# A change to a kernel

A Trainium2 kernel in raw Bass. Each change is traced through the code before it is run; then its result is given, and at the end why.

## The inputs

From the reference program:

~~~python
kernel_name = 'mk_gnn_preln_d4_gnn_r8_937a58'
~~~

The reference program's inputs, by name, type and shape:

~~~text
x: float32 [6250, 128]
src: int32 [100000]
dst: int32 [100000]
edge_attr_3: float32 [100000, 3]
edge_attr_50: float32 [100000, 50]
edge_attr_64: float32 [100000, 64]
edge_weight: float32 [100000]
L0_gnn_W_lin: float32 [128, 128]
L0_gnn_b_lin: float32 [128]
L0_gnn_W_att: float32 [256, 4]
L0_gnn_b_att: float32 [4]
L1_gnn_Wdesc: float32 [128, 64]
L1_gnn_Wi: float32 [128, 128]
L1_gnn_bi: float32 [128]
L1_gnn_Wj: float32 [128, 128]
L1_gnn_bj: float32 [128]
L1_gnn_Wri1: float32 [3, 128, 128]
L1_gnn_bri1: float32 [3, 128]
L1_gnn_Wri2: float32 [3, 128, 128]
L1_gnn_bri2: float32 [3, 128]
L1_gnn_Wd: float32 [128, 128]
L1_gnn_bd: float32 [128]
L1_gnn_u: float32 [128]
L1_gnn_Wra1: float32 [2, 128, 128]
L1_gnn_bra1: float32 [2, 128]
L1_gnn_Wra2: float32 [2, 128, 128]
L1_gnn_bra2: float32 [2, 128]
L2_gnn_msg_w: float32 [256, 128]
L2_gnn_msg_b: float32 [128]
L2_gnn_msg_g: float32 [128]
L2_gnn_msg_beta: float32 [128]
L2_gnn_upd_w: float32 [256, 128]
L2_gnn_upd_b: float32 [128]
L2_gnn_upd_g: float32 [128]
L2_gnn_upd_beta: float32 [128]
L2_gnn_gate_w: float32 [128, 1]
L2_gnn_gate_b: float32 [1]
L3_gnn_mlp_w1: float32 [128, 50]
L3_gnn_mlp_b1: float32 [128]
L3_gnn_mlp_w2: float32 [128, 128]
L3_gnn_mlp_b2: float32 [128]
L3_gnn_lin1_w: float32 [128, 128]
L3_gnn_lin2_w: float32 [128, 128]
L3_gnn_lin2_b: float32 [128]
~~~

## The kernel

This version passes the check below. Parts that the changes do not touch are left out, as marked.

~~~python
from contextlib import ExitStack
import concourse.bass as bass
from concourse import mybir
ALU = mybir.AluOpType
ACT = mybir.ActivationFunctionType
F32 = mybir.dt.float32
BF16 = mybir.dt.bfloat16
I32 = mybir.dt.int32
AX = mybir.AxisListType.X
P = 128
N = 6250
E = 100000
NB = -(-N // P)
NP = NB * P
GT = 8
T = 784
EP = T * P
PAD_KEY = NP - 1
SLOTS = T + NB - 1
G = 4
STEPS = SLOTS // G
H = 128
HEADS = 4
A50, A64, A3 = 50, 64, 3
C64 = A50
CM = A50 + A64
NREC = CM + A3 + 1
W_DST, W_SRC, W_POS, W_SJ = NREC, NREC + 1, NREC + 2, NREC + 4
RING = 8
SPARE = 16
QUAD = 4
META = 8
# ... lines 33 to 38 left out
MATS = ["W_lin", "Wi", "Wj", "Wri1_0", "Wri1_1", "Wri1_2", "Wri2_0", "Wri2_1", "Wri2_2", "Wd", "Wra1_0", "Wra1_1",
        "Wra2_0", "Wra2_1", "msg_top", "msg_bottom", "upd_top", "upd_bottom", "lin1", "lin2", "mlp_w2", "mlp_w1",
        "Wdesc", "W_att"]
VECS = ["bi", "bri1_0", "bri1_1", "bri1_2", "bri2_0", "bri2_1", "bri2_2", "bd", "u", "bra1_0", "bra1_1", "bra2_0",
# ... lines 43 to 48 stand in the diff
        self.i, self.half, self.par, self.fourth, self.quad, self.ring = i, half, par, fourth, quad, ring
class Chain:
    def __init__(self, eng, sem):
        self.eng, self.sem = eng, sem
        self.done, self.loop, self.per = 0, None, 0
# ... lines 54 to 57 left out
    def wait(self, back=0):
        n = self.done - back
        if n <= 0:
            return
        self.eng.wait_ge(self.sem, n if self.loop is None else self.loop * self.per + n)
def run_steps(eng, chain, stages, n, unroll=2):
# ... lines 64 to 67 left out
    def one(r, k=None):
# ... lines 69 to 88 left out
        before = chain.done
        one(first + u)
        chain.per = chain.per + chain.done - before if u else chain.done - before
# ... lines 92 to 102 left out
def wait_step(eng, sem, st, back=0):
    v = st.i + (1 - back)
    if isinstance(v, int) and v <= 0:
        return
    eng.wait_ge(sem, v)
def take_waits(eng, tally):
    eng.sem_inc(tally, 1)
def wait_load(eng, sems, st, n):
    eng.wait_ge(sems[st.par], st.half * (16 * n) + 16 * n)
def wait_quad(eng, r, name, st, n):
    eng.wait_ge(r[f"{name}{st.quad}"], st.fourth * (16 * n) + 16 * n)
# ... lines 114 to 123 left out
def dram(kn, name, shape, dt=F32):
    return kn.nc.dram_tensor(name, shape, dt, kind="Internal").ap()
def phase(kn, name, build, psums=(), sbufs=(), sems=(), pairs=()):
# ... lines 127 to 150 left out
def setup(kn, ctx):
    nc = kn.nc
    def sb(name, shape, dt=F32):
        return ctx.enter_context(nc.sbuf_tensor(name, shape, dt))
    kn.X = sb("x_nodes", [P, NB, H])
    kn.ident = sb("ident", [P, P])
    kn.identb = sb("identb", [P, P], BF16)
    kn.ones = sb("ones", [P, P])
    kn.before = sb("before", [P, P])
    kn.beforeb = sb("beforeb", [P, P], BF16)
    kn.iota = sb("iota", [P, P])
    kn.iotab = sb("iotab", [P, P], BF16)
# ... lines 163 to 170 stand in the diff
    kn.local = sb("local", [P, 2, SLOTS])
    kn.tile_of = sb("tile_of", [P, SLOTS])
def node_buffers(kn, ctx):
    def sb(name, shape, dt=F32):
        return ctx.enter_context(kn.nc.sbuf_tensor(name, shape, dt))
    kn.place = sb("k_place", [P, SLOTS], I32)
    kn.src_of = sb("k_src_of", [P, SLOTS], I32)
    kn.dst_of = sb("k_dst_of", [P, SLOTS], I32)
    kn.wt = sb("k_wt", [P, SLOTS])
    kn.cut = sb("k_cut", [P, SLOTS])
    kn.W = sb("k_weights", [P, len(MATS), H])
    kn.V = sb("k_vectors", [P, len(VECS)])
    kn.R = sb("k_rows", [P, len(ROWS), H])
    kn.Hn = sb("h_nodes", [P, NB, H])
    kn.AC = sb("acc", [P, NB, H])
    kn.TB = sb("table", [P, NB, H])
    kn.MT = sb("spare", [P, NB, H])
def flat(kn, t):
    return t[:, :, :].rearrange("p b h -> p (b h)")
def constants(kn):
    ins = kn.ins
    def build(r):
        def gpsimd(e, ch):
# ... lines 194 to 196 left out
            ch(e.tensor_copy(kn.iota[:, :], r["ii"][:, :]))
            e.tensor_copy(kn.pcol[:, :], r["ip"][:, :]).then_inc(r["ready"], 1)
        def vector(e, ch):
# ... lines 200 to 205 stand in the diff
            ch(e.tensor_copy(kn.iotab[:, :], kn.iota[:, :]))
            ch(e.tensor_scalar(kn.ident[:, :], kn.iota[:, :], kn.pcol[:, 0:1], None, ALU.is_equal))
            ch(e.tensor_scalar(kn.before[:, :], kn.iota[:, :], kn.pcol[:, 0:1], None, ALU.is_gt))
# ... lines 209 to 212 left out
        def sync(e, ch):
            full = (N // P) * P
            e.dma_start(kn.X[:, 0:N // P, :], ins["x"][0:full, :].rearrange("(b p) h -> p b h", p=P)).then_inc(r["ld"], 16)
            e.dma_start(kn.X[0:N - full, N // P, :], ins["x"][full:N, :]).then_inc(r["ld"], 16)
            e.wait_ge(r["ld"], 32)
        def scalar(e, ch):
            pass
        return dict(gpsimd=gpsimd, vector=vector, sync=sync)
    def build0(r):
        def vector(e, ch):
            ch(e.memset(kn.X[:, NB - 1, :], 0.0))
            ch.wait()
        return dict(vector=vector)
    phase(kn, "clear", build0)
    phase(kn, "const", build, sbufs=[("ii", [P, P], I32), ("ip", [P, 1], I32)], sems=["ready", "ld"])
def split_keys(kn):
    kn.lo_rows = dram(kn, "lo_rows", (2, EP), BF16)
    kn.khi = kn.keys_ctx.enter_context(kn.nc.sbuf_tensor("khi", [P, 2, T], F32))
    kn.klo = kn.keys_ctx.enter_context(kn.nc.sbuf_tensor("klo", [P, 2, T], F32))
    kn.kin = kn.keys_ctx.enter_context(kn.nc.sbuf_tensor("kin", [P, 2, T], I32))
    kn.klob = kn.keys_ctx.enter_context(kn.nc.sbuf_tensor("klob", [P, 2, T], BF16))
    kn.khib = kn.keys_ctx.enter_context(kn.nc.sbuf_tensor("khib", [P, 2, T], BF16))
# ... lines 235 to 255 left out
        return dict(sync=sync, vector=vector)
    phase(kn, "keys", build, sbufs=[("lin", [P, 2, T], I32), ("linb", [P, 2, T], BF16), ("a", [P, 2, T], I32),
                                     ("b", [P, 2, T], I32), ("c", [P, 2, T], I32)], sems=["ld", "lo", "st"])
def one_hots(kn, e, r, st, what, at=None):
    at = st.par if at is None else at
    w = P if what == "lo" else NB
    src = kn.klob if what == "lo" else kn.khib
    tiles = src[:, :, bass.ds(st.i * GT, GT)]
    return e.tensor_tensor(r["oh" + what][:, at, :, :, :], tiles.unsqueeze(3).to_broadcast([P, 2, GT, w]),
                           kn.iotab[:, None, None, 0:w].to_broadcast([P, 2, GT, w]), ALU.is_equal)
# ... lines 266 to 269 left out
            def hot(st):
                wait_step(e, r["pe"], st, 2)
                one_hots(kn, e, r, st, "lo")
                one_hots(kn, e, r, st, "hi").then_inc(r["hot"], 1)
# ... lines 274 to 288 left out
        return dict(vector=vector, tensor=tensor)
# ... lines 290 to 305 left out
                        ins = e.matmul(r["tiles"][:, q, h, 0:half], kn.ones[:, :],
                                       r["lt"][:, q, c, h * half:(h + 1) * half], start=(c == 0), stop=(c == nt - 1))
# ... lines 308 to 349 left out
                    ch(e.tensor_copy(kn.slot_reg[64 * q:64 * q + 32, cols], r["tiles"][0:32, q, h, 0:half]))
# ... lines 351 to 353 left out
                ch(e.tensor_copy(kn.tile_of[:, h * half:(h + 1) * half], r["tiles"][:, 1, h, 0:half]))
# ... lines 355 to 359 left out
        return dict(tensor=tensor, gpsimd=gpsimd, vector=vector)
# ... lines 361 to 365 left out
               sems=["sums", "iota", "less", "counted"])
def sort(kn):
    n = T // GT
    rec_tiles = kn.ins["rec"].rearrange("(t p) c -> p t c", p=P)
    kn.sorted = dram(kn, "sorted_records", (EP, P))
# ... lines 371 to 383 left out
            ch(e.tensor_copy(r["before"][:, 1, :, :, GT], kn.start[:, :, :]))
# ... lines 385 to 391 left out
                e.tensor_scalar(r["ohT"][:, st.par, :, :], r["rows"][:, st.par, :, :], kn.pcol[:, 0:1], None,
                                ALU.is_equal).then_inc(r["hot"], 1)
# ... lines 394 to 405 left out
                ch(e.tensor_tensor_scan(r["before"][:, st.par, :, :, :].rearrange("p q k t -> p (q k t)"),
                                        r["keep"][:, :, :, :].rearrange("p q k t -> p (q k t)"),
                                        r["own"][:, st.par, :, :, :].rearrange("p q k t -> p (q k t)"),
                                        0.0, ALU.mult, ALU.add))
# ... lines 410 to 418 left out
                ch(e.tensor_copy(r["rec"][:, st.par, :, W_DST:W_SRC + 1].rearrange("p t q -> p q t"), tiles))
# ... lines 420 to 422 left out
                ch(e.tensor_copy(r["idx"][:, st.par, :], r["pos"][:, 0, :]))
                e.tensor_scalar(r["rec"][:, st.par, :, W_POS], r["pos"][:, 1, :], 0.0, None, ALU.add
                                ).then_inc(r["placed"], 1)
# ... lines 426 to 434 left out
            def load_records(st):
                wait_free(e, r["sent"], st, GT)
                e.dma_start(r["rec"][:, st.par, :, 0:NREC], rec_tiles[:, bass.ds(st.i * GT, GT), :]
                            ).then_inc(r["rec_ld"][st.par], 16)
# ... lines 439 to 484 left out
        return dict(sync=sync, vector=vector, scalar=scalar, tensor=tensor, gpsimd=gpsimd)
    phase(kn, "sort", build, psums=[("same", [P, 4, 4, P], F32), ("rank", [P, 2, GT, 64], F32), ("count", [P, 2, BANK], F32)],
               sbufs=[("rows", [P, 2, 2, GT * P], BF16), ("rec", [P, 2, GT, P], F32), ("ohlo", [P, 2, 2, GT, P], BF16),
# ... lines 488 to 491 left out
               sems=["cleared", "hot_part", "hot", "counted", "own_ok", "scanned", "same_done", "masked", "ranked", "placed"],
               pairs=["ld", "rec_ld", "sent"])
def slot_columns(kn):
# ... lines 495 to 498 left out
    def build(r):
        def sync(e, ch):
            for n, t in ((kn.W, kn.ins["mats"]), (kn.V, kn.ins["vecs"])):
                e.dma_start(n[tuple([slice(None)] * len(t.shape))], t).then_inc(r["wld"], 16)
            e.dma_start(kn.R[:, :, :].rearrange("p r h -> p (r h)"),
                        kn.ins["rows"].to_broadcast([P, len(ROWS) * H])).then_inc(r["wld"], 16)
            for c in range(T // chunk):
                e.dma_start(meta[:, c * chunk:(c + 1) * chunk, :], srt[:, c * chunk:(c + 1) * chunk, CM:CM + META]
# ... lines 507 to 512 stand in the diff
                tiles = slot_values(kn, e, kn.slot_regs["vector"], st, 0)
                for j in range(G):
                    ch(e.tensor_copy(r["m"][:, bass.ds((st.i * G + j) * META, META)],
# ... lines 516 to 518 left out
            e.wait_ge(r["other_half"], 1)
# ... lines 520 to 525 left out
            e.wait_ge(r["spare"], 1)
            ch(e.tensor_copy(dump[:, :], r["ispare"][:, :]))
            ch.wait()
            ch(e.scalar_tensor_tensor(a[:, :], kn.local[:, 0, :], 0.0, a[:, :], ALU.is_ge, ALU.mult))
            ch(e.tensor_tensor(b[:, :], m[:, :, 6], dump[:, :], ALU.subtract))
            ch.wait()
# ... lines 532 to 538 stand in the diff
        def scalar(e, ch):
            e.wait_ge(r["ld"], 16 * (T // chunk))
            def pick(st):
                tiles = slot_values(kn, e, kn.slot_regs["scalar"], st, 0, STEPS // 2)
                for j in range(G):
                    ch(e.activation(r["m"][:, bass.ds((st.i * G + j + SLOTS // 2) * META, META)],
                                    meta[:, bass.ds(tiles[j], 1), :].rearrange("p a c -> p (a c)"), ACT.Copy))
# ... lines 546 to 554 stand in the diff
    i = VECS.index(name)
    return kn.V[:, i:i + 1]
def row(kn, name):
    return kn.R[:, ROWS.index(name), :]
def block(kn, t, b):
    return flat(kn, t)[:, bass.ds(b * P, P)]
def layernorm(kn, name, src=None, dst=None, func=ACT.Relu):
    src, dst = src or kn.X, dst or kn.Hn
    def build(r):
        def vector(e, ch):
            def stats(st):
                ch(e.bn_stats(r["six"][:, bass.ds(st.i * 6, 6)], block(kn, src, st.i)))
# ... lines 567 to 571 left out
            mv = r["mv"][:, :].rearrange("p (b k) -> p b k", k=2)
            e.tensor_copy(r["var"][:, :], mv[:, :, 1]).then_inc(r["var_ok"], 1)
            e.wait_ge(r["std"], 1)
            ch(e.reciprocal(r["rstd"][:, :], r["var"][:, :]))
            ch.wait()
            e.scalar_tensor_tensor(r["shift"][:, :], mv[:, :, 0], -1.0, r["rstd"][:, :], ALU.mult, ALU.mult
                                   ).then_inc(r["scales"], 1)
        def scalar(e, ch):
# ... lines 580 to 582 left out
            def norm(st):
                ch(e.activation(block(kn, dst, st.i), block(kn, src, st.i), func,
                                bias=r["shift"][:, bass.ds(st.i, 1)], scale=r["rstd"][:, bass.ds(st.i, 1)]))
            run_steps(e, ch, [(norm, 0)], NB)
            ch.wait()
        return dict(vector=vector, scalar=scalar)
    phase(kn, name, build, sbufs=[("six", [P, 6 * NB], F32), ("mv", [P, 2 * NB], F32), ("var", [P, NB], F32),
                                   ("rstd", [P, NB], F32), ("shift", [P, NB], F32)],
               sems=["var_ok", "std", "scales"])
# ... lines 592 to 594 left out
            def turn(st):
                wait_step(e, r["fetched"], st)
                wait_step(e, r["hT_ok"], st, 2)
                e.transpose(r["pA"][:, st.par, 0:P], r["hb"][:, st.par, :], kn.ident[:, :]).then_inc(r["turned"], 1)
# ... lines 599 to 635 left out
                e.tensor_tensor(kn.sij[:, bass.ds(st.i * 2 * HEADS, 2 * HEADS)], r["pD"][:, st.par, 0:2 * HEADS],
                                row(kn, "b_att")[:, 0:2 * HEADS], ALU.add).then_inc(r["s_ok"], 1)
# ... lines 638 to 647 left out
            e.scalar_tensor_tensor(r["at"][:, :], r["none"][:, :], BIG, kn.start[:, 1, :], ALU.mult, ALU.add
                                   ).then_inc(r["rows_ok"], 1)
        def sync(e, ch):
            e.wait_ge(r["rows_ok"], 1)
            e.dma_start(kn.firsts.rearrange("(p c) k -> p (c k)", p=P), flat(kn, kn.MT)).then_inc(r["zeroed"], 16)
            e.wait_ge(r["zeroed"], 16)
# ... lines 654 to 660 left out
        return dict(tensor=tensor, scalar=scalar, vector=vector, sync=sync, gpsimd=gpsimd)
    kn.firsts = dram(kn, "firsts", (EP, 8))
# ... lines 663 to 668 left out
def hot_stage(kn, e, r, q, free, back=2, iota=None):
    iota = kn.iota if iota is None else iota
    def hot(st):
        wait_step(e, free, st, back)
        for j in range(G):
            ins = e.tensor_scalar(r["oh"][:, st.par, j, :], iota[:, :],
                                  kn.local[:, q, bass.ds(st.i * G + j, 1)], None, ALU.is_equal)
        ins.then_inc(r["hot"], 1)
# ... lines 677 to 684 left out
        e.activation(one_hot(st), one_hot(st), ACT.Relu, bias=kn.ones[:, 0:1], scale=-1.0).then_inc(r["hot"], 1)
    return hot
def turn_hot_stage(kn, e, r, banks=2, ident=None):
    ident = kn.ident if ident is None else ident
    def turn(st):
        wait_step(e, r["hot"], st)
        wait_step(e, r["ohT_ok"], st, banks)
        for j in range(G):
            ins = e.transpose(r["pT"][:, st.par % banks, j, :], r["oh"][:, st.par, j, :], ident[:, :])
        ins.then_inc(r["turned"], 1)
    return turn
def copy_hot_stage(kn, e, r, used, banks=2):
# ... lines 697 to 702 left out
def slot_values(kn, e, regs, st, which, first=0):
    e.load(regs, kn.slot_reg[which:which + 1, bass.ds(st.i * G + first * G, G)])
    return [e.snap(g, min_val=0, max_val=(T if which % 64 == 0 else NB) - 1) for g in regs]
# ... lines 706 to 714 left out
            ins = e.tensor_tensor(acc, acc, r["pR"][:, st.par, j, :], ALU.add)
# ... lines 716 to 879 left out
        def scalar(e, ch):
            e.wait_ge(r["diffs"], 1)
            ch(e.activation(d0, d0, ACT.Exp))
            ch(e.activation(d1, d1, ACT.Exp))
            e.activation(r["mm"][:, :], r["mm"][:, :], ACT.Exp).then_inc(r["exps"], 1)
# ... lines 885 to 935 left out
def idx_stage(kn, e, r, columns, sems, n=G):
    def idx(st):
        wait_free(e, r[sems], st, n)
        e.tensor_copy(r["idx"][:, st.par, :], columns[:, bass.ds(st.i * G, G)]).then_inc(r["idx_ok"], 1)
    return idx
# ... lines 941 to 970 left out
        def scalar(e, ch):
            def exp(st):
                wait_step(e, r["a_ok"], st)
                e.activation(r["a"][:, st.par, :, :], r["a"][:, st.par, :, :], ACT.Exp).then_inc(r["exp_ok"], 1)
            run_steps(e, ch, [(exp, 0)], STEPS)
# ... lines 976 to 1014 left out
        def sync(e, ch):
            for c in range(T // chunk):
                e.dma_start(m[:, c * chunk:(c + 1) * chunk, :], recs[:, c * chunk:(c + 1) * chunk, CM:CM + 6]
                            ).then_inc(r["ld"], 16)
            e.wait_ge(r["ld"], 16 * (T // chunk))
# ... lines 1020 to 1096 left out
        def scalar(e, ch):
            run_steps(e, ch, [(fetch_stage(kn, e, r, kn.Hn), 0)], NB)
        def tensor(e, ch):
            def turn(st):
                wait_step(e, r["fetched"], st)
                wait_step(e, r["copied"], st, 2)
                e.transpose(r["pA"][:, st.par, 0:P], r["hb"][:, st.par, :], kn.ident[:, :]).then_inc(r["turned"], 1)
            run_steps(e, ch, [(turn, 0)], NB)
# ... lines 1105 to 1116 left out
    def exp(st):
        wait(st)
        ch(e.activation(part(r, st), part(r, st), ACT.Exp))
    def log(st):
        e.activation(part(r, st), part(r, st), ACT.Ln, bias=kn.half1[:, 0:1], scale=0.5).then_inc(done, 1)
# ... lines 1122 to 1125 left out
    def minus_abs(st):
        e.scalar_tensor_tensor(part(r, st), sec(kn, src, st), -1.0, sec(kn, src, st), ALU.mult, ALU.min
                               ).then_inc(done, 1)
# ... lines 1129 to 1168 left out
        def scalar(e, ch):
            log_sections(kn, e, ch, r, lambda st: wait_step(e, r["n1"], st), r["log1"])
            if w1:
                log_sections(kn, e, ch, r, lambda st: wait_step(e, r["n2"], st), r["log2"])
        def tensor(e, ch):
            if w1:
                run_steps(e, ch, [(product_stage(kn, e, w1, kn.MT, r["ssp1"], r["n2"], r["p"], r["lin_ok"]), 0)], NSEC)
            run_steps(e, ch, [(product_stage(kn, e, w2, inner, r["ssp2" if w1 else "ssp1"], r["done"], r["q"],
                                             r["out_ok"]), 0)], NSEC)
# ... lines 1178 to 1188 left out
        def scalar(e, ch):
            log_sections(kn, e, ch, r, lambda st: wait_step(e, r["n1"], st), r["log1"])
            log_sections(kn, e, ch, r, lambda st: wait_step(e, r["n2"], st), r["log2"])
        def tensor(e, ch):
            run_steps(e, ch, [(product_stage(kn, e, "Wi", kn.MT, r["ssp1"], r["n2"], r["p"], r["lin_ok"]), 0)], NSEC)
# ... lines 1194 to 1198 left out
        def scalar(e, ch):
            run_steps(e, ch, [(fetch_stage(kn, e, r, kn.MT, used="lin_ok"), 0)], NB)
            e.wait_ge(r["n1"], NB)
            log_sections(kn, e, ch, r, lambda st: None, r["log1"])
# ... lines 1203 to 1239 left out
        def sync(e, ch):
            run_steps(e, ch, [(load_records(kn, e, r, C64, A64, r["rec_turned"]), 0)], STEPS)
# ... lines 1242 to 1293 left out
        def vector(e, ch):
            run_steps(e, ch, [(biased_stage(kn, e, ch, r, dst, b, r["n1"]), 0)], NSEC)
            run_steps(e, ch, [(ssp_stage(kn, e, r, dst, dst, r["log1"], r["ssp1"]), 0)], NSEC)
            e.wait_ge(r["ssp1"], NSEC)
        def scalar(e, ch):
            log_sections(kn, e, ch, r, lambda st: wait_step(e, r["n1"], st), r["log1"])
# ... lines 1300 to 1316 left out
        def scalar(e, ch):
            run_steps(e, ch, [(fetch_stage(kn, e, r, src), 0)], NB)
        def tensor(e, ch):
            def turn(st):
                wait_step(e, r["fetched"], st)
                wait_step(e, r["added"], st, 2)
                e.transpose(r["pA"][:, st.par, 0:P], r["hb"][:, st.par, :], kn.ident[:, :]).then_inc(r["turned"], 1)
            run_steps(e, ch, [(turn, 0)], NB)
# ... lines 1325 to 1339 left out
def tables(kn, name, w_table, w_rows=None, bias=None, rows=None, stored=None):
    def build(r):
        def tensor(e, ch):
            def turn(st):
                wait_step(e, r["fetched"], st)
                wait_step(e, r["hT_ok"], st, 2)
                e.transpose(r["pA"][:, st.par, 0:P], r["hb"][:, st.par, :], kn.ident[:, :]).then_inc(r["turned"], 1)
# ... lines 1347 to 1360 left out
        def vector(e, ch):
            def out(st):
# ... lines 1363 to 1366 left out
                e.tensor_copy(block(kn, kn.TB, st.i), r["pB"][:, st.par, 0:P]).then_inc(r["tab_ok"], 1)
            run_steps(e, ch, [(out, 0)], NB)
            e.wait_ge(r["tab_ok"], NB)
        def sync(e, ch):
            def store(st):
                wait_step(e, r["tab_ok"], st)
                e.dma_start(rows[bass.ds(st.i * P, P), :], r["a"][:, st.par, :]).then_inc(r["st"][st.par], 16)
# ... lines 1374 to 1376 left out
        def sync_table(e, ch):
            out = stored.rearrange("(b p) h -> p b h", p=P)
            for c in range(7):
                e.wait_ge(r["tab_ok"], 7 * (c + 1))
                e.dma_start(out[:, 7 * c:7 * (c + 1), :], kn.TB[:, 7 * c:7 * (c + 1), :]).then_inc(r["st"][0], 16)
            e.wait_ge(r["st"][0], 16 * 7)
        return dict(tensor=tensor, scalar=scalar, vector=vector, sync=sync if w_rows else sync_table)
# ... lines 1384 to 1480 stand in the diff
            ch(e.tensor_scalar(r["f"][:, :], kn.count[:, 0, :], 1e-8, None, ALU.add))
            ch(e.tensor_scalar(r["valid"][:, :], kn.count[:, 0, :], 0.0, None, ALU.is_gt))
            ch.wait()
# ... lines 1484 to 1487 left out
            def mean(st):
                wait_step(e, r["turned"], st, 2)
# ... lines 1490 to 1497 left out
        def tensor(e, ch):
            def turn(st):
# ... lines 1500 to 1503 left out
                e.transpose(r["pA"][:, st.par, P:2 * P], r["mb"][:, st.par, :], kn.ident[:, :]).then_inc(r["turned"], 1)
# ... lines 1505 to 1518 left out
    phase(kn, "l2u", build, psums=[(n, [P, 2, BANK], F32) for n in ("pA", "pC")],
               sbufs=[("hb", [P, 2, P], F32), ("mb", [P, 2, P], F32), ("T", [P, 2, 2 * P], F32), ("f", [P, NB], F32),
                      ("valid", [P, NB], F32)],
               sems=["fetched", "mean_ok", "turned", "T_ok", "lin_ok", "out_ok"])
def l2_close(kn):
    X, Hn, MT, AC = (t[:, :, :] for t in (kn.X, kn.Hn, kn.MT, kn.AC))
    def over(name):
        return row(kn, name).unsqueeze(1).to_broadcast([P, NB, H])
    def build(r):
        def vector(e, ch):
# ... lines 1529 to 1535 left out
            e.tensor_scalar(r["z"][:, :], r["z"][:, :], row(kn, "gate_b")[:, 0:1], None, ALU.add).then_inc(r["z_ok"], 1)
# ... lines 1537 to 1546 left out
        def scalar(e, ch):
            e.wait_ge(r["z_ok"], 1)
            e.activation(r["z"][:, :], r["z"][:, :], ACT.Exp, scale=-1.0).then_inc(r["exp_ok"], 1)
# ... lines 1550 to 1581 stand in the diff
                wait_step(e, r["hot"], st)
                wait_step(e, r["prod_ok"], st)
                wait_step(e, r["added"], st, 2)
                for j in range(G):
# ... lines 1586 to 1627 stand in the diff
                wait_step(e, r["summed"], st, 2)
                e.tensor_tensor(r["prod"][:, st.par, :, :], r["pW"][:, st.par, :, :],
                                row(kn, "mlp_b2").unsqueeze(1).to_broadcast([P, G, H]), ALU.add).then_inc(r["w_ok"], 1)
                wait_load(e, r["got"], st, G)
# ... lines 1632 to 1648 stand in the diff
        def sync(e, ch):
            full = (N // P) * P
            e.dma_start(kn.out[0:full, :].rearrange("(b p) h -> p b h", p=P), kn.X[:, 0:N // P, :]).then_inc(r["st"], 16)
            e.dma_start(kn.out[full:N, :], kn.X[0:N - full, N // P, :]).then_inc(r["st"], 16)
            e.wait_ge(r["st"], 32)
        return dict(sync=sync)
    phase(kn, "store", build, sems=["st"])
def layout(inp):
# ... lines 1657 to 1660 left out
    rec = np.zeros((EP, NREC), np.float32)
# ... lines 1662 to 1681 left out
            v[f"b{k}_{i}"] = f["L1_gnn_b" + k][i]
    att = f["L0_gnn_W_att"]
    m["W_att"] = np.concatenate([att[:H], att[H:]], axis=1)
# ... lines 1685 to 1690 stand in the diff
    for n in ("msg_b", "msg_g", "msg_beta", "upd_b", "upd_g", "upd_beta"):
        w[n] = f["L2_gnn_" + n]
    a["rows"] = np.zeros((1, len(ROWS) * H), np.float32)
# ... lines 1694 to 1696 left out
def build_program(nc, ins, out, upto="all", dump=None):
    kn = Buffers()
    kn.nc, kn.ins, kn.out = nc, ins, out
    kn.tally = nc.alloc_semaphore("tally")
    kn.slot_regs = {n: [e.alloc_register(f"slot{j}") for j in range(G)]
                    for n, e in (("vector", nc.vector), ("tensor", nc.tensor), ("scalar", nc.scalar), ("sync", nc.sync))}
    with ExitStack() as ctx:
        setup(kn, ctx)
        constants(kn)
        with ExitStack() as keys_ctx:
# ... lines 1707 to 1713 left out
                dump(kn, "start", kn.start[:, :, :]); dump(kn, "slot", kn.slot_reg[:, :]); return
            sort(kn)
            if upto == "sort":
# ... lines 1717 to 1722 stand in the diff
            l0_nodes(kn)
            l0_scores(kn)
            if upto == "l0s":
# ... lines 1726 to 1783 left out
~~~

## The check

Each version is built for the chip and then run in the instruction-level simulator with its race detector on. The run must end, and the outputs must be finite and agree with the reference within bounds. A version can fail by a data race, a semaphore race, a deadlock, NaN or inf, wrong values, a read of memory that it has not written, or a refusal by the build. The simulator fills memory that was never written with NaN and refuses most reads of bytes that still belong to an earlier tile. The race detector takes semaphore waits and drains, with what follows from them, as order. Queue order serves between TensorE's matmuls and transposes, except in the row-tile case below; on another engine it does not order a compute instruction's write after an earlier compute instruction's read, whatever the distance. It also counts as data races, when nothing orders them, two engines on one PSUM bank and 32-partition quadrant, reads included; two matmuls from different row tiles of one tiling mode into one bank and quadrant; and two Pool instructions in which different Q7 cores both read or both write the same 16 partitions, the cores being counted from each operand's start partition. A wait on an engine's compute instruction covers its earlier compute instructions. Most reads of SBUF or PSUM bytes last written under another tensor's name are refused, padding included.

## Change 1, to the kernel above

~~~diff
--- before.py
+++ after.py
@@ -43,6 +43,8 @@
         "bra2_1", "mlp_b1", "lin2_b"]
 ROWS = ["b_lin", "bj", "msg_b", "msg_g", "msg_beta", "upd_b", "upd_g", "upd_beta", "gate_w", "mlp_b2", "b_att", "gate_b"]
 BANK = 512
+LN2 = 0.6931471805599453
+CAP = 20.0
 assert SLOTS % (2 * G) == 0 and T % GT == 0 and NP % SEC == 0 and EP < BIG
 class Step:
     def __init__(self, i, half, par, fourth, quad, ring):
@@ -163,8 +165,10 @@
     kn.pcol = sb("pcol", [P, 1])
     kn.zero1 = sb("zero1", [P, 1])
     kn.half1 = sb("half1", [P, 1])
+    kn.cap1 = sb("cap1", [P, 1])
     kn.eps1 = sb("eps1", [P, 1])
     kn.hp1 = sb("half_pi", [P, 1])
+    kn.softcols = sb("softcols", [P, 2])
     kn.start = sb("start", [P, 2, NB])
     kn.count = sb("count", [P, 2, NB])
     kn.slot_reg = sb("slot_reg", [P, SLOTS], I32)
@@ -200,6 +204,7 @@
             ch(e.memset(kn.ones[:, :], 1.0))
             ch(e.memset(kn.zero1[:, :], 0.0))
             ch(e.memset(kn.half1[:, :], 0.5))
+            ch(e.memset(kn.cap1[:, :], CAP))
             ch(e.memset(kn.eps1[:, :], EPS))
             ch(e.memset(kn.hp1[:, :], 1.5707963267948966))
             e.wait_ge(r["ready"], 1)
@@ -507,6 +512,12 @@
                             ).then_inc(r["ld"], 16)
             e.wait_ge(r["ld"], 16 * (T // chunk))
             e.wait_ge(r["wld"], 48)
+            e.wait_ge(r["row_ok"], 1)
+            out = kn.dst_local.rearrange("(s p) -> s p", p=P)
+            e.dma_start(out[0:6 * P, :].rearrange("(c s) p -> s c p", s=P),
+                        r["lrow"][:, 0:6 * P].rearrange("s (c p) -> s c p", p=P)).then_inc(r["wld"], 16)
+            e.dma_start(out[6 * P:SLOTS, :], r["lrow"][0:SLOTS - 6 * P, 6 * P:7 * P]).then_inc(r["wld"], 16)
+            e.wait_ge(r["wld"], 80)
         def vector(e, ch):
             e.wait_ge(r["ld"], 16 * (T // chunk))
             def pick(st):
@@ -532,7 +543,18 @@
             ch(e.tensor_tensor(a[:, :], b[:, :], a[:, :], ALU.mult))
             ch.wait()
             ch(e.tensor_tensor(kn.place[:, :], a[:, :], dump[:, :], ALU.add))
-            ch.wait()
+            e.tensor_scalar(b[:, :], kn.local[:, 0, :], -1.0, 255.0, ALU.max, ALU.min).then_inc(r["clipped"], 1)
+            e.wait_ge(r["turned"], 1)
+            ch(e.tensor_copy(r["lrow"][:, 0:4 * P], r["pk"][:, 0, :]))
+            ch(e.tensor_copy(r["lrow"][:, 4 * P:6 * P], r["pk"][:, 1, 0:2 * P]))
+            e.tensor_copy(r["lrow"][0:SLOTS - 6 * P, 6 * P:7 * P], r["pk"][0:SLOTS - 6 * P, 1, 2 * P:3 * P]).then_inc(r["row_ok"], 1)
+            ch.wait()
+        def tensor(e, ch):
+            e.wait_ge(r["clipped"], 1)
+            for c in range(7):
+                n = min(P, SLOTS - c * P)
+                ins = e.transpose(r["pk"][0:n, c // 4, (c % 4) * P:(c % 4 + 1) * P], b[:, c * P:c * P + n], kn.ident[:, :])
+            ins.then_inc(r["turned"], 1)
         def gpsimd(e, ch):
             e.iota(r["ispare"][:, :], [[0, SLOTS // SPARE], [P, SPARE]], base=EP, channel_multiplier=1
                    ).then_inc(r["spare"], 1)
@@ -546,9 +568,11 @@
             run_steps(e, ch, [(pick, 0)], STEPS // 2)
             ch.wait()
             e.sem_inc(r["other_half"], 1)
-        return dict(sync=sync, vector=vector, scalar=scalar, gpsimd=gpsimd)
-    phase(kn, "slots", build, sbufs=[("m", [P, SLOTS * META], F32), ("ispare", [P, SLOTS], I32)],
-               sems=["ld", "wld", "other_half", "spare"])
+        return dict(sync=sync, vector=vector, scalar=scalar, gpsimd=gpsimd, tensor=tensor)
+    kn.dst_local = dram(kn, "dst_local", (SLOTS * P,), BF16)
+    phase(kn, "slots", build, psums=[("pk", [P, 2, BANK], F32)],
+               sbufs=[("lrow", [P, 7 * P], BF16), ("m", [P, SLOTS * META], F32), ("ispare", [P, SLOTS], I32)],
+               sems=["ld", "wld", "other_half", "spare", "clipped", "turned", "row_ok"])
 def mat(kn, name, rows=P):
     return kn.W[0:rows, MATS.index(name), :]
 def vec(kn, name):
@@ -1384,97 +1408,112 @@
     phase(kn, name, build, psums=[(n, [P, 2, BANK], F32) for n in ("pA", "pB", "pC")],
                sbufs=[(n, [P, 2, P], F32) for n in ("hb", "hT", "a")],
                sems=["fetched", "turned", "hT_ok", "lin_ok", "tab_ok"], pairs=["st"])
+def center(kn):
+    def build(r):
+        def vector(e, ch):
+            rows = (mat(kn, "msg_top"), mat(kn, "msg_bottom"), row(kn, "msg_b"))
+            for k, t in enumerate(rows):
+                ch(e.tensor_reduce(r["sum"][:, k:k + 1], t, AX, ALU.add))
+            ch.wait()
+            ch(e.tensor_scalar(r["sum"][:, :], r["sum"][:, :], 1.0 / H, None, ALU.mult))
+            ch.wait()
+            for k, t in enumerate(rows):
+                ch(e.tensor_scalar(t, t, r["sum"][:, k:k + 1], None, ALU.subtract))
+            ch(e.tensor_scalar(kn.softcols[:, 0:1], vec(kn, "mlp_b1"), -1.0, CAP, ALU.mult, ALU.add))
+            ch(e.tensor_scalar(kn.softcols[:, 1:2], vec(kn, "mlp_b1"), -LN2, None, ALU.add))
+            ch.wait()
+        return dict(vector=vector)
+    phase(kn, "center", build, sbufs=[("sum", [P, 3], F32)])
 def l2_edges(kn):
-    def one_hot(st, j):
-        return flat(kn, kn.MT)[:, bass.ds((st.ring * G + j) * P, P)]
-    def one_hots_of(st):
-        return flat(kn, kn.MT)[:, bass.ds(st.ring * G * P, G * P)].rearrange("p (j c) -> p j c", j=G)
-    def build(r):
+    def build(r):
+        def sync(e, ch):
+            def load(st):
+                wait_step(e, r["turned"], st, 4)
+                e.dma_start(r["lrow"][:, st.quad, :],
+                            kn.dst_local[None, bass.ds(st.i * (G * P), G * P)].to_broadcast([P, G * P])
+                            ).then_inc(r[f"ld{st.quad}"], 16)
+            run_steps(e, ch, [(load, 0)], STEPS, QUAD)
         def gpsimd(e, ch):
-            run_steps(e, ch, [(gather_stage(kn, e, r, kn.l2_rows, H, r["v_ok"]), 0)], STEPS, RING)
-        def tensor(e, ch):
-            def turn(st):
-                wait_step(e, r["hot"], st)
-                wait_step(e, r["ohT_ok"], st, 2)
-                for j in range(G):
-                    ins = e.transpose(r["pT"][:, st.par, j, :], one_hot(st, j), kn.ident[:, :])
-                ins.then_inc(r["turned"], 1)
+            run_steps(e, ch, [(gather_stage(kn, e, r, kn.l2_rows, H, r["v_ok"]), 0)], STEPS, QUAD)
+        def tensor(e, ch):
             def v(st):
                 blocks = slot_values(kn, e, kn.slot_regs["tensor"], st, 32)
                 wait_load(e, r["got"], st, G)
-                wait_step(e, r["normed"], st, 4)
+                wait_step(e, r["scaled"], st, 4)
                 e.matmul(r["pV"][:, st.quad, :, :].rearrange("p j c -> p (j c)"), kn.ident[:, :],
                          r["rows"][:, st.quad, :, :].rearrange("p j c -> p (j c)"), start=True, stop=False,
                          skip_group_check=True)
-                wait_step(e, r["ohT_ok"], st)
+                wait_step(e, r["turned"], st)
                 for j in range(G):
                     ins = e.matmul(r["pV"][:, st.quad, j, :], r["ohT"][:, st.par, j, :], block(kn, kn.TB, blocks[j]),
                                    start=False, stop=(j == G - 1), skip_group_check=True)
                 ins.then_inc(r["v_ok"], 1)
             def add(st):
                 wait_step(e, r["z_ok"], st)
+                wait_step(e, r["hot"], st)
                 wait_step(e, r["added"], st, 2)
                 for j in range(G):
-                    ins = e.matmul(r["pR"][:, st.par, j, :], one_hot(st, j), r["z"][:, st.quad, j, :],
+                    ins = e.matmul(r["pR"][:, st.par, j, :], r["oh"][:, st.quad, j, :], r["z"][:, st.quad, j, :],
                                    start=True, stop=True)
                 ins.then_inc(r["summed"], 1)
-            run_steps(e, ch, [(turn, 1), (v, 2), (add, 6)], STEPS, RING)
-        def scalar(e, ch):
-            def root(st):
-                wait_step(e, r["stats"], st)
-                e.activation(r["std"][:, st.par, :], r["mv"][:, st.par, :, 1], ACT.Sqrt, bias=kn.eps1[:, 0:1]
-                             ).then_inc(r["std_ok"], 1)
-            def norm(st):
-                wait_step(e, r["scales"], st)
+            run_steps(e, ch, [(add, 6), (v, 2)], STEPS, QUAD)
+        def scalar(e, ch):
+            def square(st):
+                wait_step(e, r["v_ok"], st)
+                wait_step(e, r["std_ok"], st, 2)
+                for j in range(G):
+                    ch(e.activation(r["sq"][:, j, :], r["pV"][:, st.quad, j, :], ACT.Square, scale=H ** -0.5,
+                                    accum_out=r["var"][:, st.par, j:j + 1]))
+                ch.wait()
+                e.activation(r["std"][:, st.par, :], r["var"][:, st.par, :], ACT.Sqrt, bias=kn.eps1[:, 0:1]
+                             ).then_inc(r["squared"], 1)
+            def relu(st):
+                wait_step(e, r["affine"], st)
+                e.activation(r["z"][:, st.quad, :, :], r["z"][:, st.quad, :, :], ACT.Relu).then_inc(r["z_ok"], 1)
+            run_steps(e, ch, [(relu, 5), (square, 3)], STEPS, QUAD)
+        def vector(e, ch):
+            def turned(st):
+                wait_quad(e, r, "ld", st, 1)
+                wait_step(e, r["v_ok"], st, 2)
+                e.tensor_scalar(r["ohT"][:, st.par, :, :].rearrange("p j c -> p (j c)"), r["lrow"][:, st.quad, :],
+                                kn.pcol[:, 0:1], None, ALU.is_equal).then_inc(r["turned"], 1)
+            def std(st):
+                wait_step(e, r["squared"], st)
+                wait_step(e, r["scaled"], st, 2)
+                e.reciprocal(r["rstd"][:, st.par, :], r["std"][:, st.par, :]).then_inc(r["std_ok"], 1)
+            def affine(st):
+                wait_step(e, r["std_ok"], st)
                 wait_step(e, r["summed"], st, 4)
                 for j in range(G):
-                    ins = e.activation(r["z"][:, st.quad, j, :], r["pV"][:, st.quad, j, :], ACT.Identity,
-                                       bias=r["shift"][:, st.par, j:j + 1], scale=r["rstd"][:, st.par, j:j + 1])
-                ins.then_inc(r["normed"], 1)
-            hot = scalar_hot_stage(kn, e, ch, r, 0, one_hots_of, r["summed"], RING)
-            run_steps(e, ch, [(root, 3), (norm, 4), (copy_hot_stage(kn, e, r, r["v_ok"]), 1), (hot, 0)], STEPS, RING)
-        def vector(e, ch):
-            def stats(st):
-                wait_step(e, r["v_ok"], st)
-                wait_step(e, r["normed"], st, 2)
-                ch.wait()
-                for j in range(G):
-                    ch(e.bn_stats(r["six"][:, st.par, j, :], r["pV"][:, st.quad, j, :]))
-                ch.wait()
-                take_waits(e, kn.tally)
-                for j in range(G):
-                    ins = e.bn_aggr(r["mv"][:, st.par, j, :], r["six"][:, st.par, j, :])
+                    ins = e.scalar_tensor_tensor(r["z"][:, st.quad, j, :], r["pV"][:, st.quad, j, :],
+                                                 r["rstd"][:, st.par, j:j + 1], row(kn, "msg_g"), ALU.mult, ALU.mult)
                     if j < G - 1:
                         ch(ins)
-                ins.then_inc(r["stats"], 1)
-            def scales(st):
-                wait_step(e, r["std_ok"], st)
-                wait_step(e, r["normed"], st, 2)
-                ch(e.reciprocal(r["rstd"][:, st.par, :], r["std"][:, st.par, :]))
-                ch.wait()
-                e.scalar_tensor_tensor(r["shift"][:, st.par, :], r["mv"][:, st.par, :, 0], -1.0, r["rstd"][:, st.par, :],
-                                       ALU.mult, ALU.mult).then_inc(r["scales"], 1)
-            def act(st):
-                wait_step(e, r["normed"], st)
+                ins.then_inc(r["scaled"], 1)
+                ch.wait()
+                wait_step(e, r["scaled"], st)
                 z = r["z"][:, st.quad, :, :]
-                ch(e.tensor_tensor(z, z, row(kn, "msg_g").unsqueeze(1).to_broadcast([P, G, H]), ALU.mult))
-                ch.wait()
-                ch(e.tensor_tensor(z, z, row(kn, "msg_beta").unsqueeze(1).to_broadcast([P, G, H]), ALU.add))
-                ch.wait()
+                e.tensor_tensor(z, z, row(kn, "msg_beta").unsqueeze(1).to_broadcast([P, G, H]), ALU.add
+                                ).then_inc(r["affine"], 1)
+            def hot(st):
+                wait_step(e, r["summed"], st, 4)
                 for j in range(G):
-                    ins = e.tensor_scalar(r["z"][:, st.quad, j, :], r["z"][:, st.quad, j, :], 0.0,
-                                          kn.wt[:, bass.ds(st.i * G + j, 1)], ALU.max, ALU.mult)
-                ins.then_inc(r["z_ok"], 1)
-            run_steps(e, ch, [(scales, 4), (stats, 3), (act, 5), (idx_stage(kn, e, r, kn.src_of, "got"), 0),
-                              (add_stage(kn, e, ch, r, 0), 7)], STEPS, RING)
+                    ins = e.tensor_scalar(r["oh"][:, st.quad, j, :], kn.iota[:, :],
+                                          kn.local[:, 0, bass.ds(st.i * G + j, 1)],
+                                          kn.wt[:, bass.ds(st.i * G + j, 1)], ALU.is_equal, ALU.mult)
+                    if j < G - 1:
+                        ch(ins)
+                ins.then_inc(r["hot"], 1)
+            run_steps(e, ch, [(add_stage(kn, e, ch, r, 0), 7), (std, 4), (hot, 4), (affine, 4),
+                              (idx_stage(kn, e, r, kn.src_of, "got"), 0), (turned, 1)], STEPS, QUAD)
             e.wait_ge(r["added"], STEPS)
-        return dict(gpsimd=gpsimd, tensor=tensor, scalar=scalar, vector=vector)
-    phase(kn, "l2e", build, psums=[("pT", [P, 2, G, P], F32), ("pV", [P, 4, G, P], F32), ("pR", [P, 2, G, P], F32)],
-               sbufs=[("rows", [P, 4, G, H], F32), ("ohT", [P, 2, G, P], F32),
-                      ("z", [P, 4, G, H], F32), ("six", [P, 2, G, 6], F32), ("mv", [P, 2, G, 2], F32),
-                      ("std", [P, 2, G], F32), ("rstd", [P, 2, G], F32), ("shift", [P, 2, G], F32), ("idx", [P, 2, G], I32)],
-               sems=["idx_ok", "hot", "turned", "ohT_ok", "v_ok", "stats", "std_ok", "scales", "normed", "z_ok",
-                     "summed", "added"], pairs=["got"])
+        return dict(sync=sync, gpsimd=gpsimd, tensor=tensor, scalar=scalar, vector=vector)
+    phase(kn, "l2e", build, psums=[("pV", [P, 4, G, P], F32), ("pR", [P, 2, G, P], F32)],
+               sbufs=[("rows", [P, 4, G, H], F32), ("lrow", [P, 4, G * P], BF16), ("ohT", [P, 2, G, P], F32),
+                      ("oh", [P, 4, G, P], F32), ("z", [P, 4, G, H], F32), ("sq", [P, G, H], F32),
+                      ("var", [P, 2, G], F32), ("std", [P, 2, G], F32), ("rstd", [P, 2, G], F32), ("idx", [P, 2, G], I32)],
+               sems=["idx_ok", "turned", "v_ok", "squared", "std_ok", "scaled", "affine", "z_ok", "hot", "summed", "added"]
+               + [f"ld{j}" for j in range(4)], pairs=["got"])
 def l2_update(kn):
     def build(r):
         def vector(e, ch):
@@ -1550,32 +1589,43 @@
         return dict(vector=vector, scalar=scalar)
     phase(kn, "l2c", build, sbufs=[("z", [P, NB], F32), ("g", [P, NB], F32)], sems=["z_ok", "exp_ok"])
 def l3_edges(kn):
-    ring = lambda t, st: flat(kn, t)[:, bass.ds(st.ring * G * P, G * P)]
-    hidden, logs = kn.TB, kn.MT
+    wide = 64
     def build(r):
         def sync(e, ch):
-            run_steps(e, ch, [(load_records(kn, e, r, 0, A50, r["rec_turned"]), 0)], STEPS)
+            def load(st):
+                tiles = slot_values(kn, e, kn.slot_regs["sync"], st, 64)
+                wait_step(e, r["rec_turned"], st, 2)
+                for j in range(G):
+                    e.dma_start(r["rec"][:, st.par, j, 0:A50], kn.by_src_rec[bass.ds(tiles[j] * P, P), 0:A50]
+                                ).then_inc(r["ld"][st.par], 16)
+            e.wait_ge(r["cleared"], 1)
+            run_steps(e, ch, [(load, 0)], STEPS)
         def gpsimd(e, ch):
-            run_steps(e, ch, [(gather_stage(kn, e, r, kn.l3_rows, H, r["prod_ok"]), 0)], STEPS, RING)
+            run_steps(e, ch, [(gather_stage(kn, e, r, kn.l3_rows, H, r["prod_ok"]), 0)], STEPS, QUAD)
         def tensor(e, ch):
             def turn_rec(st):
                 wait_load(e, r["ld"], st, G)
-                wait_step(e, r["dT_ok"], st, 1)
+                wait_step(e, r["dT_ok"], st, 2)
                 take_waits(e, kn.tally)
-                for j in range(G):
-                    ins = e.transpose(r["pD"][0:A50, j, :], r["rec"][:, st.par, j, :], kn.ident[:, :])
+                for u in range(2):
+                    ins = e.transpose(r["pD"][:, st.par, u, :],
+                                      r["rec"][:, st.par, 2 * u:2 * u + 2, :].rearrange("p j c -> p (j c)"),
+                                      kn.ident[:, :])
                 ins.then_inc(r["rec_turned"], 1)
             def hid(st):
                 wait_step(e, r["dT_ok"], st)
-                wait_step(e, r["y_ok"], st, 2)
-                e.matmul(r["pH"][:, st.par, :], mat(kn, "mlp_w1", A50),
-                         r["dT"][0:A50, st.par, :, :].rearrange("p j c -> p (j c)"), start=True, stop=True
-                         ).then_inc(r["h_done"], 1)
-            def mults(st):
+                wait_step(e, r["s_ok"], st, 2)
+                for h in range(2):
+                    at = slice(h * wide, h * wide + A50)
+                    ins = e.matmul(r["pH"][:, st.par, h * 2 * P:(h + 1) * 2 * P], kn.W[at, MATS.index("mlp_w1"), :],
+                                   r["dT"][at, st.par, :, :].rearrange("p u c -> p (u c)"), start=True, stop=True)
+                ins.then_inc(r["h_done"], 1)
+            def filt(st):
                 wait_step(e, r["s_ok"], st)
                 wait_step(e, r["w_ok"], st, 2)
                 for j in range(G):
-                    ins = e.matmul(r["pW"][:, st.par, j, :], ring(hidden, st)[:, j * P:(j + 1) * P], mat(kn, "mlp_w2"),
+                    at = (j % 2) * 2 + j // 2
+                    ins = e.matmul(r["pW"][:, st.par, j, :], r["s"][:, st.par, at * P:(at + 1) * P], mat(kn, "mlp_w2"),
                                    start=True, stop=True)
                 ins.then_inc(r["w_done"], 1)
             def add(st):
@@ -1586,42 +1636,37 @@
                     ins = e.matmul(r["pR"][:, st.par, j, :], r["prod"][:, st.par, j, :], r["oh"][:, st.par, j, :],
                                    start=True, stop=True)
                 ins.then_inc(r["summed"], 1)
-            run_steps(e, ch, [(turn_rec, 0), (hid, 1), (mults, 6), (add, 7)], STEPS, RING)
-        def scalar(e, ch):
+            run_steps(e, ch, [(add, 5), (filt, 3), (hid, 1), (turn_rec, 0)], STEPS)
+        def scalar(e, ch):
+            e.preload_act_table_set("natural_log_exp_and_others")
             def copy_rec(st):
                 wait_step(e, r["rec_turned"], st)
                 wait_step(e, r["h_done"], st, 2)
-                e.activation(r["dT"][0:A50, st.par, :, :], r["pD"][0:A50, :, :], ACT.Copy).then_inc(r["dT_ok"], 1)
-            def y(st):
+                e.activation(r["dT"][:, st.par, :, :], r["pD"][:, st.par, :, :], ACT.Copy).then_inc(r["dT_ok"], 1)
+            def soft(st):
                 wait_step(e, r["h_done"], st)
-                wait_step(e, r["w_done"], st, RING)
-                e.activation(ring(hidden, st), r["pH"][:, st.par, :], ACT.Identity, bias=vec(kn, "mlp_b1")
-                             ).then_inc(r["y_ok"], 1)
-            def exp(st):
-                wait_step(e, r["n_ok"], st)
-                e.activation(ring(logs, st), ring(logs, st), ACT.Exp).then_inc(r["e_ok"], 1)
-            def log(sts):
-                for st in sts:
-                    wait_step(e, r["e_ok"], st)
-                    e.activation(ring(logs, st), ring(logs, st), ACT.Ln, bias=kn.half1[:, 0:1], scale=0.5
-                                 ).then_inc(r["l_ok"], 1)
-            run_steps(e, ch, [(copy_rec, 0), (y, 1), (exp, 1), (log, QUAD, QUAD)], STEPS, RING)
-        def vector(e, ch):
-            def minus_abs(st):
-                wait_step(e, r["y_ok"], st)
-                wait_step(e, r["s_ok"], st, RING)
-                e.scalar_tensor_tensor(ring(logs, st), ring(hidden, st), -1.0, ring(hidden, st), ALU.mult, ALU.min
-                                       ).then_inc(r["n_ok"], 1)
+                wait_step(e, r["s_ok"], st, 2)
+                t = r["soft"][:, st.par, :]
+                ch(e.activation(t, r["pH"][:, st.par, :], ACT.Relu, bias=kn.softcols[:, 0:1], scale=-1.0))
+                ch.wait()
+                ch(e.activation(t, t, ACT.Exp, bias=kn.cap1[:, 0:1], scale=-1.0))
+                ch.wait()
+                e.activation(t, t, ACT.Ln, bias=kn.half1[:, 0:1], scale=0.5).then_inc(r["log_ok"], 1)
+            run_steps(e, ch, [(soft, 1), (copy_rec, 0)], STEPS)
+        def vector(e, ch):
             def ssp(st):
-                wait_step(e, r["l_ok"], st)
-                e.scalar_tensor_tensor(ring(hidden, st), ring(hidden, st), 0.0, ring(logs, st), ALU.max, ALU.add
-                                       ).then_inc(r["s_ok"], 1)
+                wait_step(e, r["log_ok"], st)
+                wait_step(e, r["w_done"], st, 2)
+                e.scalar_tensor_tensor(r["s"][:, st.par, :], r["pH"][:, st.par, :], kn.softcols[:, 1:2],
+                                       r["soft"][:, st.par, :], ALU.add, ALU.max).then_inc(r["s_ok"], 1)
             def hot(st):
                 wait_step(e, r["summed"], st, 2)
                 for j in range(G):
                     ins = e.tensor_scalar(r["oh"][:, st.par, j, :], kn.iota[:, :],
                                           kn.local[:, 1, bass.ds(st.i * G + j, 1)],
                                           kn.cut[:, bass.ds(st.i * G + j, 1)], ALU.is_equal, ALU.mult)
+                    if j < G - 1:
+                        ch(ins)
                 ins.then_inc(r["hot"], 1)
             def prod(st):
                 wait_step(e, r["w_done"], st)
@@ -1632,17 +1677,19 @@
                 wait_step(e, r["w_ok"], st)
                 e.tensor_tensor(r["prod"][:, st.par, :, :], r["prod"][:, st.par, :, :], r["rows"][:, st.quad, :, :],
                                 ALU.mult).then_inc(r["prod_ok"], 1)
+            e.memset(r["rec"][:, :, :, :], 0.0).then_inc(r["cleared"], 1)
             ch(e.memset(kn.AC[:, :, :], 0.0))
             ch.wait()
-            run_steps(e, ch, [(minus_abs, 1), (ssp, 5), (idx_stage(kn, e, r, kn.dst_of, "got"), 4), (hot, 6), (prod, 7),
-                              (add_stage(kn, e, ch, r, 1), 8)], STEPS, RING)
+            run_steps(e, ch, [(add_stage(kn, e, ch, r, 1), 6), (hot, 4), (prod, 4),
+                              (idx_stage(kn, e, r, kn.dst_of, "got"), 0), (ssp, 2)], STEPS, QUAD)
             e.wait_ge(r["added"], STEPS)
         return dict(sync=sync, tensor=tensor, scalar=scalar, vector=vector, gpsimd=gpsimd)
-    phase(kn, "l3e", build, psums=[("pD", [P, G, P], F32), ("pH", [P, 2, BANK], F32), ("pW", [P, 2, G, P], F32),
+    phase(kn, "l3e", build, psums=[("pD", [P, 2, 2, P], F32), ("pH", [P, 2, BANK], F32), ("pW", [P, 2, G, P], F32),
                                     ("pR", [P, 2, G, P], F32)],
-               sbufs=[("rec", [P, 2, G, A50], F32), ("oh", [P, 2, G, P], F32), ("rows", [P, 4, G, H], F32),
-                      ("dT", [A50, 2, G, P], F32), ("prod", [P, 2, G, P], F32), ("idx", [P, 2, G], I32)],
-               sems=["hot", "rec_turned", "dT_ok", "h_done", "y_ok", "n_ok", "e_ok", "l_ok", "s_ok",
+               sbufs=[("rec", [P, 2, G, wide], F32), ("oh", [P, 2, G, P], F32), ("rows", [P, 4, G, H], F32),
+                      ("dT", [P, 2, 2, P], F32), ("prod", [P, 2, G, P], F32), ("soft", [P, 2, BANK], F32),
+                      ("s", [P, 2, BANK], F32), ("idx", [P, 2, G], I32)],
+               sems=["cleared", "hot", "rec_turned", "dT_ok", "h_done", "log_ok", "s_ok",
                      "w_done", "w_ok", "prod_ok", "idx_ok", "summed", "added"], pairs=["ld", "got"])
 def store(kn):
     def build(r):
@@ -1685,6 +1732,8 @@
     a["mats"] = np.zeros((P, len(MATS), H), np.float32)
     for i, n in enumerate(MATS):
         a["mats"][:m[n].shape[0], i, :m[n].shape[1]] = m[n]
+        if n == "mlp_w1":
+            a["mats"][64:64 + A50, i, :] = m[n]
     a["vecs"] = np.ascontiguousarray(np.stack([v[n] for n in VECS], axis=1))
     w = {"b_lin": f["L0_gnn_b_lin"], "bj": f["L1_gnn_bj"], "mlp_b2": f["L3_gnn_mlp_b2"], "b_att": f["L0_gnn_b_att"],
          "gate_w": f["L2_gnn_gate_w"][:, 0], "gate_b": f["L2_gnn_gate_b"]}
@@ -1717,6 +1766,7 @@
                 dump(kn, "srt", kn.sorted); return
         node_buffers(kn, ctx)
         slot_columns(kn)
+        center(kn)
         with ExitStack() as l0:
             kn.sij = l0.enter_context(nc.sbuf_tensor("sij", [P, NB * 2 * HEADS], F32))
             layernorm(kn, "ln0")
~~~

### Trace

1. Hunks in order.
- Constants `LN2`, `CAP`.
- `setup`: SBUF columns `cap1`, `softcols`.
- `constants`: memset of `cap1`.
- `slot_columns` sync: two stores `lrow` to DRAM `dst_local` on `wld`, final wait 80.
- `slot_columns` vector and tensor: clip into `b`, seven transposes into PSUM `pk`, three copies into `lrow`; a `ch.wait()` moves down; semaphores `clipped`, `turned`, `row_ok`.
- `center`: new phase, rewrites `msg_top`, `msg_bottom`, `msg_b`, fills `softcols`.
- `l2_edges`: rewritten; `lrow`, `ohT`, `oh`, `sq`, `var`; unroll `QUAD`.
- `l3_edges`: rewritten; `rec` 64 wide, `pD` [P,2,2,P], `hid` split into two matmuls into `pH`, `soft`, `s`.
- `layout`: second copy of `mlp_w1` at rows 64 to 113.
- `build_program`: calls `center`.

2. Slots, the clip. SLOTS = 784 + 49 − 1 = 832, STEPS = 208. The vector queue now reads:
`ch(e.tensor_tensor(a, b, a, mult))`, `ch.wait()`, `ch(e.tensor_tensor(kn.place, a, dump, add))`, then `e.tensor_scalar(b, kn.local[:, 0, :], ...)`.
Is `b` overwritten while still read? Its last reader is the multiply, and `ch.wait()` stands between the two. The neighbouring add reads `a` and `dump`. The definitions of `b` and `dump` are left out; the printed `tensor_tensor(b, m[..6], dump, subtract)` uses them as two separate buffers. The trailing `ch.wait()` still covers `place`.

3. Slots, transposes. c = 0..3 fill `pk` bank 0, columns 0 to 511; c = 4, 5 fill bank 1, columns 0 to 255; c = 6 has n = 832 − 768 = 64 and writes partitions 0 to 63, columns 256 to 383. The three copies read exactly these ranges, after `turned` ≥ 1, which hangs on the last transpose. `row_ok` hangs on the last copy and covers the earlier two. The stores read `lrow[:, 0:768]` and `lrow[0:64, 768:896]`, all written. `wld`: 48 is waited before two more DMAs are issued, and 48 + 32 = 80. Values −1 to 255 are exact in bf16.

4. `center`. Three reduces, wait, scale, wait, three in-place subtractions on separate regions, two column writes. `softcols` is written here, before `l3e` reads it; `cap1` is written in `constants`. The ordering between phases lies in `phase`, whose body is left out. Centering each row of the weights and the bias makes the output mean zero, which fits the dropped `shift`.

5. `l2_edges`, buffers.
- `lrow[quad]`: load i waits `turned` ≥ i − 3, the reader of step i − 4; the reader waits `ld{quad}` ≥ 16·(fourth + 1). Step 5: quad 1, value 32.
- `ohT[par]`: writer waits `v_ok` ≥ i − 1; the matmul waits `turned` ≥ i + 1.
- `pV[quad]`: 4 × 128 fp32 = 2 KiB, one bank each. Writer waits `scaled` ≥ i − 3. ScalarE reads in `square` after `v_ok`; VectorE reads in `affine` after `std_ok`, which follows `squared`, so the two readers of one bank are ordered.
- `z[quad]`: `affine` waits `summed` ≥ i − 3, `relu` waits `affine`, `add` waits `z_ok`.
- `oh[quad]`: writer waits `summed` ≥ i − 3, reader waits `hot`.
- `std[par]`, `var[par]`: `square` waits `std_ok` ≥ i − 1, which follows `squared` of step i − 2.
- `sq[:, j]` is rewritten each step; the previous step's `ch.wait()` covers it.
- `rstd[par]`: writer waits `scaled` ≥ i − 1.
PSUM: 4 + 2 = 6 banks. Each of these pairs has its line.

6. `l2_edges`, progress. On trip t TensorE runs `add(t−6)` then `v(t−2)`. `add(t−6)` needs `relu(t−6)`, issued by ScalarE on trip t − 1, and `added` of step t − 8, issued by VectorE on trip t − 1. VectorE `add_stage(t−7)` needs `summed` from TensorE trip t − 1; `std(t−4)` needs `square(t−4)` from trip t − 1. `turned(t−1)` needs `v(t−3)` from trip t − 1. The printed waits all point backwards. `gather_stage`, `add_stage` and the middle of `run_steps` are left out.

7. `l3_edges`, records. `rec` is zeroed and sync waits `cleared` ≥ 1, so padding columns 50 to 63 are written. Each transpose takes [128, 2 × 64], giving 128 output partitions: record 2u on partitions 0 to 49, record 2u + 1 on 64 to 113. `copy_rec` copies all 128 partitions, so `dT` is fully written. `kn.by_src_rec` is defined in lines left out.

8. `pD` banks. Shape [P, 2, 2, P] fp32 is 2 × 2 × 128 × 4 = 2048 bytes per partition. PSUM total: 2048 + 4096 + 4096 + 4096 = 14336 of 16384 bytes, which fits. If `pD` is bank-aligned, par 0 (bytes 0 to 1023) and par 1 (1024 to 2047) share one bank. The old wait was `wait_step(e, r["dT_ok"], st, 1)`; the new one is `st, 2`. `turn_rec(0)` has no wait and writes par 0. `copy_rec(0)` reads par 0 after `rec_turned` ≥ 1. `turn_rec(1)` waits `dT_ok` ≥ 1 + 1 − 2 = 0, which is no wait. Does it write the bank while ScalarE reads it? The stage list is `[(add, 5), (filt, 3), (hid, 1), (turn_rec, 0)]`. On trip 1, `hid(0)` stands first and waits `dT_ok` ≥ 1 on the TensorE queue, so `turn_rec(1)` follows `copy_rec(0)`. On trip 100, `hid(99)` waits `dT_ok` ≥ 100 before `turn_rec(100)`. With stages issued in list order, that wait closes the suspicion.

9. `hid`, the two matmuls. h = 0: `at` = 0:50, stationary `kn.W[0:50, ...]`, moving `dT[0:50, par]`, output `pH[:, par, 0:256]`. h = 1: `at` = 64:114, both operands start at partition 64, output `pH[:, par, 256:512]`. The Trainium skill, "TensorE: Matmul & The Clock Gate", states that the row tile position comes from the operands' start partition, so these are row tiles 0 and 64, both with K = 50 and 128 output partitions, hence one tiling mode. `pH` is [P, 2, 512] fp32, so `pH[:, par, :]` is one 2 KiB bank, and both outputs span all 128 partitions of it. Is anything between them? The loop `for h in range(2)` holds no wait, and only the last carries `then_inc(r["h_done"], 1)`. The Trainium skill, "PSUM — Partial Sum Buffer", says different row tiles may not access one bank together, that software must synchronise them, and that disjoint columns do not help. The check withholds queue order across row tiles of one tiling mode that write one bank and quadrant. This pair is a data race from `hid(0)` on, on every schedule.

10. Remaining `l3e` places. `pH[par]`: ScalarE reads after `h_done`, VectorE after `log_ok`, and the next writer waits `s_ok` ≥ i − 1. `s[par]`: writer waits `w_done` ≥ i − 1. Column order: block `at` = h·2 + u holds record j = 2u + h, matching `(j % 2) * 2 + j // 2`. `soft`: exp(min(y, 20)) stays finite, and the max with y − ln 2 takes over for large y. `preload_act_table_set` is new; the Trainium skill does not say how the builder treats it.

11. Weighing. Slots, `center` and `l2_edges` close on printed lines, and the shared `pD` bank is closed by the wait in `hid`. A build refusal over `preload_act_table_set` or an unseen name is possible and unproven. The row-tile pair into one `pH` bank is certain once `l3e` runs. The forecast is a data race at the first `hid`.

Verdict before the run: it fails with a data race (chance of passing: 12 in 100).

### Result

The version failed with a data race.

~~~text
PsumBankConflict: PSUM bank conflict (core 0): PE WRITE(l3e_pH) and the earlier PE WRITE(l3e_pH) both use PSUM bank 1, partitions 0-31, and nothing orders them: the earlier instruction is PE instruction #15768 and engine PE is only synchronized with PE instructions through #15767. PSUM collision: two Tensor Engine matmuls from different row tiles (stationary operands at SBUF partitions 0 and 64, tiling mode 64x128) write the same PSUM bank quadrant (partitions 0-127 and 0-127) without ordering. The PE array runs different row tiles of one tiling mode concurrently; on trn2 this is NRT error 1004 (PSUM_COLLISION) at 4 or more fp32 columns per matmul and silently wrong sums at 1-2 columns.
Prior Instruction I-20625 :  PE Matmult wait:S[l3e_dT_ok]>=1 out=[dt.float32@l3e_pH_set:[[1024, 128], [1, 256]]] in=[dt.float32@l3e_dT_set:[[512, 50], [1, 256]], dt.float32@k_weights_set+2688:[[3072, 50], [1, 128]]] start_tensor_calc=True stop_tensor_calc=True tile_size=(64, 128) tile_position=(0, 0) 
Current Instruction I-20626 :  PE Matmult out=[dt.float32@l3e_pH_set+256:[[1024, 128], [1, 256]]] in=[dt.float32@l3e_dT_set+32768:[[512, 50], [1, 256]], dt.float32@k_weights_set+199296:[[3072, 50], [1, 128]]] start_tensor_calc=True stop_tensor_calc=True tile_size=(64, 128) tile_position=(64, 0)  update:S[l3e_h_done]++1
~~~

## Trying a fix

Step 9 found this fault: PE #15768, at `tile_position=(64, 0)`, writes bank 1 of `l3e_pH` while PE is ordered only through #15767, excluding I-20625. A completion wait between the halves is needed; separate double-buffered banks would need nine of eight.

~~~diff
--- before.py
+++ after.py
@@ -1620,4 +1620,7 @@
                     ins = e.matmul(r["pH"][:, st.par, h * 2 * P:(h + 1) * 2 * P], kn.W[at, MATS.index("mlp_w1"), :],
                                    r["dT"][at, st.par, :, :].rearrange("p u c -> p (u c)"), start=True, stop=True)
+                    if h == 0:
+                        ins.then_inc(r["h_half"], 1)
+                        wait_step(e, r["h_half"], st)
                 ins.then_inc(r["h_done"], 1)
             def filt(st):
@@ -1690,5 +1693,5 @@
                       ("dT", [P, 2, 2, P], F32), ("prod", [P, 2, G, P], F32), ("soft", [P, 2, BANK], F32),
                       ("s", [P, 2, BANK], F32), ("idx", [P, 2, G], I32)],
-               sems=["cleared", "hot", "rec_turned", "dT_ok", "h_done", "log_ok", "s_ok",
+               sems=["cleared", "hot", "rec_turned", "dT_ok", "h_done", "h_half", "log_ok", "s_ok",
                      "w_done", "w_ok", "prod_ok", "idx_ok", "summed", "added"], pairs=["ld", "got"])
 def store(kn):
~~~

The upper half now starts only after the lower half of the same step has completed, and reuse of a `pH` bank is ordered through `s_ok`. The count rises by one per step, so step i waits for i + 1, and the awaited matmul stands earlier in the queue, so no cycle arises. One more semaphore is likely affordable. The main risk is a second fault later in `l3e`, in lines left out or in the values. Chance of passing: 85 in 100.

The patched version passed the check.

The run confirms that the wait on `h_half` orders the two halves and that no second fault shows in the simulator; the patched version was not run on a chip. The patch cures the fault and gives up the overlap of the two row tiles. One slip in the try: "PE #15768, at `tile_position=(64, 0)`" is wrong, since the message gives #15768 to the earlier instruction, I-20625, at `tile_position=(0, 0)`. Also, "A completion wait between the halves is needed" is too strict: for these two matmuls as they stand, from different row tiles of one tiling mode and both over all 128 partitions, the rule asks for an order between them or for different banks, and the count of nine banks excludes only separate banks for both halves of both buffers.

## Why change 1 failed

The deciding rule comes from the Trainium skill, "PSUM — Partial Sum Buffer": different row tiles must not access one bank together, and software must synchronise them. That page reports error 1004 at 4 or more fp32 columns, and these matmuls write 256, so a chip would be harmed too. Before the change a single matmul from partition 0 filled the bank, so there was no second row tile to order.

The trace in hindsight. Step 9 decided it, with the pair, the bank and the first step that the message names. The runs settle doubts of steps 7, 10 and 11: the build accepted `preload_act_table_set` and `kn.by_src_rec`. Steps 2, 4 and 6 rested partly on left-out lines (`b`, `dump`, `phase`, `gather_stage`, `add_stage`), and the patched version passed with those places unchanged. Step 8 says that `turn_rec(0)` has no wait, which is false as written: it waits for its records through `wait_load`, and only its wait on `dT_ok` is empty. That does not change the step's conclusion. Step 8 closed the shared `pD` bank by assuming list order in `run_steps`. The patched version keeps that `pD` and that stage list, and its full run reported no conflict there. The trace named no second fault, and none showed.

To carry over. When a change makes matmuls start their operands at different partitions, such as 0 and 64, work out the row tile of each matmul and the PSUM bank and quadrants of its output. Two matmuls from different row tiles of one tiling mode that share a bank and quadrant need an order that queue order does not give, such as a semaphore wait on the first one's completion, even on disjoint columns; otherwise their outputs need different banks or different quadrants.
